# Value-edge sums reworked: full-height contraction with prebuilt slot matrices, rotated attention added last, rotated output stored in one DMA

A Trainium2 kernel in raw Bass, reviewed for correctness before it was run.

## The reference

~~~python
import numpy as np
import jax
import jax.numpy as jnp
def _softmax(x, axis=-1):
    return jax.nn.softmax(x, axis=axis)
def _gelu(x):
    return jax.nn.gelu(x, approximate=True)
def _silu(x):
    return jax.nn.silu(x)
def _sigmoid(x):
    return jax.nn.sigmoid(x)
def _layernorm(x, axis=-1, eps=1e-05):
    m = jnp.mean(x, axis=axis, keepdims=True)
    v = jnp.var(x, axis=axis, keepdims=True)
    return (x - m) / jnp.sqrt(v + eps)
def _scatter_add(tgt, idx, src, axis=0):
    return tgt.at[idx].add(src)
def _segment_sum(src, seg, n):
    return jax.ops.segment_sum(src, seg, n)
kernel_name = 'mk_metaformer_d1_conv_nchw256_r2_3c3033'
def setup_inputs(seed: int=0):
    np.random.seed(seed)
    _w = jnp.asarray
    def _rec_inputs():
        import jax
        import jax.numpy as jnp
        _gk = jax.random.key(seed)
        x = 1.167e-05 + 1 * jax.random.normal(jax.random.fold_in(_gk, 1), (1, 128, 40, 40), jnp.float32)
        return x
    x = _rec_inputs()
    def _L0_conv_setup():
        import jax, jax.numpy as jnp
        import numpy as np
        DIM = 128
        HEADS = 8
        SIZE = 40
        K = 17
        PAD = K // 2
        K2 = K * K
        def _unfold(img, k):
            B, C = (img.shape[0], img.shape[1])
            p = jax.lax.conv_general_dilated_patches(img, (k, k), (1, 1), 'VALID')
            return p.reshape(B, C * k * k, -1)
        key = jax.random.key(seed)
        ks = jax.random.split(key, 4)
        x = jax.random.normal(ks[0], (1, DIM, SIZE, SIZE), dtype=jnp.float32)
        w_qkv = jax.random.normal(ks[1], (3 * DIM, DIM), dtype=jnp.float32) * 0.05
        b_qkv = jnp.zeros((3 * DIM,), dtype=jnp.float32)
        w_proj = jax.random.normal(ks[2], (DIM, DIM), dtype=jnp.float32) * 0.05
        b_proj = jnp.zeros((DIM,), dtype=jnp.float32)
        return {'x': x, 'w_qkv': w_qkv, 'b_qkv': b_qkv, 'w_proj': w_proj, 'b_proj': b_proj}
    _L0_conv_all = _L0_conv_setup()
    _L0_conv_in = {k: v for k, v in _L0_conv_all.items() if k in ('w_qkv', 'b_qkv', 'w_proj', 'b_proj')}
    del _L0_conv_all
    def _L0_ffn_setup():
        import jax, jax.numpy as jnp
        import numpy as np
        NUM_EXPERTS = 8
        TOP_K = 2
        B, S, D = (8, 4096, 128)
        def _moe(tokens, router_w, w1, b1, w2, b2):
            N = tokens.shape[0]
            E = router_w.shape[0]
            logits = tokens.astype(jnp.float32) @ router_w.astype(jnp.float32).T
            probs = jax.nn.softmax(logits, axis=-1)
            rw, re = jax.lax.top_k(probs, TOP_K)
            if TOP_K > 1:
                rw = rw / jnp.maximum(rw.sum(-1, keepdims=True), 1e-12)
            rw = rw.astype(tokens.dtype)
            combine = jnp.zeros((N, E), tokens.dtype).at[jnp.arange(N)[:, None], re].set(rw)
            out = tokens
            for e in range(E):
                h = jax.nn.gelu(tokens @ w1[e] + b1[e], approximate=False)
                y = h @ w2[e] + b2[e]
                out = out + combine[:, e:e + 1] * y
            return out
        key = jax.random.key(seed)
        ks = jax.random.split(key, 4)
        scale = 1.0 / np.sqrt(D).astype(np.float32)
        return {'input_embeddings': jax.random.normal(ks[0], (B, S, D), jnp.float32), 'router_w': jax.random.normal(ks[1], (NUM_EXPERTS, D), jnp.float32) * scale, 'w1': jax.random.normal(ks[2], (NUM_EXPERTS, D, D), jnp.float32) * scale, 'b1': jnp.zeros((NUM_EXPERTS, D), jnp.float32), 'w2': jax.random.normal(ks[3], (NUM_EXPERTS, D, D), jnp.float32) * scale, 'b2': jnp.zeros((NUM_EXPERTS, D), jnp.float32)}
    _L0_ffn_all = _L0_ffn_setup()
    _L0_ffn_in = {k: v for k, v in _L0_ffn_all.items() if k in ('router_w', 'w1', 'b1', 'w2', 'b2')}
    del _L0_ffn_all
    return {'x': x, 'L0_conv_w_qkv': _L0_conv_in['w_qkv'], 'L0_conv_b_qkv': _L0_conv_in['b_qkv'], 'L0_conv_w_proj': _L0_conv_in['w_proj'], 'L0_conv_b_proj': _L0_conv_in['b_proj'], 'L0_ffn_router_w': _L0_ffn_in['router_w'], 'L0_ffn_w1': _L0_ffn_in['w1'], 'L0_ffn_b1': _L0_ffn_in['b1'], 'L0_ffn_w2': _L0_ffn_in['w2'], 'L0_ffn_b2': _L0_ffn_in['b2']}
def reference(x, L0_conv_w_qkv, L0_conv_b_qkv, L0_conv_w_proj, L0_conv_b_proj, L0_ffn_router_w, L0_ffn_w1, L0_ffn_b1, L0_ffn_w2, L0_ffn_b2):
    import jax
    import jax.numpy as jnp
    def _L0_conv_ref(x, w_qkv, b_qkv, w_proj, b_proj):
        import jax, jax.numpy as jnp
        import numpy as np
        DIM = 128
        HEADS = 8
        SIZE = 40
        K = 17
        PAD = K // 2
        K2 = K * K
        def _unfold(img, k):
            B, C = (img.shape[0], img.shape[1])
            p = jax.lax.conv_general_dilated_patches(img, (k, k), (1, 1), 'VALID')
            return p.reshape(B, C * k * k, -1)
        B, C, H, W = x.shape
        L = H * W
        c1 = C // HEADS
        scale = c1 ** (-0.5)
        m = jnp.ones((1, 1, H, W), dtype=x.dtype)
        m = jnp.pad(m, ((0, 0), (0, 0), (PAD, PAD), (PAD, PAD)))
        mask_w = _unfold(m, K).transpose(0, 2, 1)
        xt = x.reshape(B, C, L).transpose(0, 2, 1)
        qkv = xt @ w_qkv.T + b_qkv
        q, k, v = jnp.split(qkv, 3, axis=2)
        q = (q * scale).reshape(B, L, HEADS, c1).transpose(0, 2, 1, 3)
        def windows(t):
            img = t.transpose(0, 2, 1).reshape(B, C, H, W)
            img = jnp.pad(img, ((0, 0), (0, 0), (PAD, PAD), (PAD, PAD)))
            flat = _unfold(img, K)
            tw = flat.reshape(B, K2, C, L).transpose(0, 3, 1, 2)
            tw = tw.reshape(B, L, K2, HEADS, c1).transpose(0, 3, 1, 2, 4)
            return tw
        k_w = windows(k)
        v_w = windows(v)
        attn = jnp.einsum('bhnc,bhnlc->bhnl', q, k_w)
        attn = jax.nn.softmax(attn, axis=-1)
        attn = attn * mask_w[:, None]
        out = jnp.einsum('bhnl,bhnlc->bhnc', attn, v_w)
        out = out.transpose(0, 2, 1, 3).reshape(B, L, C)
        out = out @ w_proj.T + b_proj
        out = out.reshape(B, W, H, C).transpose(0, 3, 1, 2)
        return out
    def _L0_ffn_ref(input_embeddings, router_w, w1, b1, w2, b2):
        import jax, jax.numpy as jnp
        import numpy as np
        NUM_EXPERTS = 8
        TOP_K = 2
        B, S, D = (8, 4096, 128)
        def _moe(tokens, router_w, w1, b1, w2, b2):
            N = tokens.shape[0]
            E = router_w.shape[0]
            logits = tokens.astype(jnp.float32) @ router_w.astype(jnp.float32).T
            probs = jax.nn.softmax(logits, axis=-1)
            rw, re = jax.lax.top_k(probs, TOP_K)
            if TOP_K > 1:
                rw = rw / jnp.maximum(rw.sum(-1, keepdims=True), 1e-12)
            rw = rw.astype(tokens.dtype)
            combine = jnp.zeros((N, E), tokens.dtype).at[jnp.arange(N)[:, None], re].set(rw)
            out = tokens
            for e in range(E):
                h = jax.nn.gelu(tokens @ w1[e] + b1[e], approximate=False)
                y = h @ w2[e] + b2[e]
                out = out + combine[:, e:e + 1] * y
            return out
        b, s, d = input_embeddings.shape
        tokens = input_embeddings.reshape(b * s, d)
        return _moe(tokens, router_w, w1, b1, w2, b2).reshape(b, s, d)
    def _gn(v, G=32, eps=1e-05):
        B_, C_, H_, W_ = v.shape
        g = v.reshape(B_, G, C_ // G, H_, W_)
        m = jnp.mean(g, axis=(2, 3, 4), keepdims=True)
        s = jnp.var(g, axis=(2, 3, 4), keepdims=True)
        return ((g - m) / jnp.sqrt(s + eps)).reshape(v.shape)
    def _ln_c(v, eps=1e-06):
        m = jnp.mean(v, axis=1, keepdims=True)
        s = jnp.var(v, axis=1, keepdims=True)
        return (v - m) / jnp.sqrt(s + eps)
    def _ln_t(v, eps=1e-05):
        m = jnp.mean(v, axis=-1, keepdims=True)
        s = jnp.var(v, axis=-1, keepdims=True)
        return (v - m) / jnp.sqrt(s + eps)
    def _to_tokens(v):
        B_, C_, H_, W_ = v.shape
        return v.reshape(B_, C_, H_ * W_).transpose(0, 2, 1)
    def _from_tokens(t, like):
        B_, C_, H_, W_ = like.shape
        return t.transpose(0, 2, 1).reshape(B_, C_, H_, W_)
    x = x + _L0_conv_ref(_ln_c(x), L0_conv_w_qkv, L0_conv_b_qkv, L0_conv_w_proj, L0_conv_b_proj)
    t = _to_tokens(x)
    t = t + _L0_ffn_ref(_ln_t(t), L0_ffn_router_w, L0_ffn_w1, L0_ffn_b1, L0_ffn_w2, L0_ffn_b2)
    x = _from_tokens(t, x)
    return x
_drawn_inputs = setup_inputs
def setup_inputs(seed=0):
    import zlib
    import numpy as np
    out = dict(_drawn_inputs(seed))
    spreads = {'L0_conv_b_qkv': (0.0, 0.8),
     'L0_conv_b_proj': (0.0, 0.1),
     'L0_ffn_b1': (0.0, 0.326),
     'L0_ffn_b2': (0.0, 0.1)}
    factors = {}
    for name, (base, spread) in spreads.items():
        noise = np.random.default_rng([zlib.crc32(name.encode()), seed]).standard_normal(out[name].shape)
        drawn = base * np.exp(spread * noise) if base else spread * noise
        out[name] = jnp.asarray(drawn.astype(out[name].dtype))
    for name, factor in factors.items():
        out[name] = (out[name] * factor).astype(out[name].dtype)
    return out
~~~

## The kernel before

This version passed the check below.

Parts that the change does not touch are left out, as marked.

~~~python
from contextlib import ExitStack
import numpy as np
import concourse.bass as bass
from concourse import mybir
F32 = mybir.dt.float32
I32 = mybir.dt.int32
ALU = mybir.AluOpType
ACT = mybir.ActivationFunctionType
AX = mybir.AxisListType.X
C = 128
HEADS = 8
HC = C // HEADS
SZ = 40
L = SZ * SZ
K = 17
PAD = K // 2
K2 = K * K
PS = SZ + 2 * PAD
IMG = 3168
IMGP = PS + IMG
SLAB = (PS + 1) * K
NU = 9
FRONT, REAR = C - 1 - K, C - 1
GAP = REAR + FRONT
ZBUF = GAP + C * SLAB
NZK, NZV = 4, 4
SKEW = 1079
BIG = 1e30
Q = 400
NQ = L // Q
NB = 3
NC3 = 3 * C + K
KTW = NU * C + K
GW = 26
YP = SZ + 2 * 8 - 1
NCC = HC - 1
KH = SZ + 8
BOFF = 80
BW = 208
HB = C // 2
TKW = 216
NSPLIT = 4
KIMX = PS * (PS + 1)
NX = SZ + NCC - 1
GX = NX * (PS + 1)
GX0 = 21
XC = 4
NXC = SZ // XC
XE = XC * SZ
GROUPS = ((0, 4), (4, 8), (8, 12), (12, 15))
GIMG = (SZ - 1) * PS + SZ + NCC
TW = 32
NTW = C // TW
TS = TW // HC
NPS = TS + 1
PW, PL = 34, 8
PN = PL + PW * SZ + 4
NR = 23
E8 = 8
TT = 100
NT = L // TT
CT = Q // TT
PHASES = ((0,), (1,), (2, 3))
VGROUPS = 4
VD = (3, 3, 2, 2)
VQ = 8 * NCC
NATB = (7, 6, 7, 7)
PERMB = (0, 1, 2, 2)
CENB = (0, 1, 2, 7)
RNB = (4, 5, 4, 5)
SMALL = ((4, 0, 32), (1, 416, 424), (2, 400, 408))
COMBB = (4, 4, 2, 7)
YB = 3
NLINK = 17
# ... lines 75 to 79 left out
def consts():
# ... lines 81 to 105 left out
    t["cm"] = np.concatenate([inside(dx), inside(dx)[:, :1], inside(dx)[:, :1]], 1)
    t["hot_of"] = (p % 8)[:, None] == np.arange(8)[None]
    yy = np.arange(NR)[None] == (p // 8 + p % 8)[:, None]
    t["edge_y"] = np.stack([yy & (p % 8 == a)[:, None] for a in range(8)], 1)
    j = np.arange(NPS)[None, None] + TS * (p[:, None, None] // TW)
    yy = y[None, :, None]
    t["slot_o"] = (p[:, None, None] >= HC * (j - 1) + yy % HC) & (p[:, None, None] < HC * j + yy % HC)
    t["row_of"] = np.arange(NR)[None] == (p // 8 + p % 8)[:, None]
    t["head_of"] = head[:, None] == p[None] % 8
    t["unperm"] = (HC * (p % 8) + p // 8)[:, None] == p[None]
    t["perm"] = t["unperm"].T
    t["slot_of"] = (np.arange(56)[None] - 24) == head[:, None]
    t["iota"] = np.broadcast_to(np.arange(8) - 8, (C, 8))
    off, at, parts = 0, {}, []
    for n, a in t.items():
        a = np.asarray(a, np.float32).reshape(C, -1)
        at[n] = (off, a.shape[1])
        off += a.shape[1]
        parts.append(a)
    return at, np.ascontiguousarray(np.concatenate(parts, 1))
CAT, CTAB = consts()
def touched_tile(u, i):
    top = 8 * u + TS * i + NPS - 2
    ys = [y for y in range(SZ) if 8 * u + TS * i - GW <= y + y // HC <= top]
    return (ys[0], ys[-1] + 1) if ys else None
EDGES = [x for x in range(SZ) if not PAD <= x < SZ - PAD]
# ... lines 132 to 152 left out
def program(nc, x_in, wq_t, wqr_t, wk_t, wv_t, wp_t, bq_rot, bq_n, bkv, bproj, rw_t, w1, b1_t, w2, b2, ctab, out):
    with ExitStack() as ctx:
        def sb(name, cols, dt=F32):
            return ctx.enter_context(nc.sbuf_tensor(name, [C, cols], dt))
        def sem(name):
            return ctx.enter_context(nc.semaphore(name))
        def dram(name, n):
            return nc.dram_tensor(name, [n], F32, kind="Internal")
        def v(t, off, *dims, parts=C, p0=0):
            pitch = t[:].ap[0][0]
            return bass.AP(t[:].tensor, t[:].offset + p0 * pitch + off, [[pitch, parts]] + [list(d) for d in dims])
        def dv(t, off, *dims):
            return bass.AP(t[:].tensor, off, [list(d) for d in dims])
        con = sb("con", CTAB.shape[1])
        def cv(name, *dims, off=0, parts=C):
            o, n = CAT[name]
            return v(con, o + off, *(dims or [(1, n)]), parts=parts)
        kimg, vimg = sb("kimg", IMGP), sb("vimg", IMGP)
        xt, xln = sb("xt", 3 * NCC * SZ), sb("xln", NCC * XE)
        qrot, sbd = sb("qrot", SZ * YP), sb("sbd", SZ * YP)
        ebs = sb("ebs", L + 2 * NU * C)
        ebd, skb = ebs[:, 0:L], ebs[:, L:L + 2 * NU * C]
        wide = sb("wide", L + NX * SZ)
        frot = wide[:, 0:L]
        tok = frot
        att = [v(kimg, L + k * Q, (1, Q)) for k in range(NQ)]
        fin = [v(vimg, L + k * Q, (1, Q)) for k in range(NQ)]
        rn = [v(qrot, k * Q, (1, Q)) for k in range(NQ)]
        lg = wide[:, L:2 * L]
        dkx = wide[:, L:L + NX * SZ]
        qn = frot
        qb = [xln]
        qy = ebd
        den, rt = sb("den", SZ * NB), sb("rt", SZ * NB)
        uv = [sb(f"uv{i}", SLAB) for i in range(2)]
        sk = [skb[:, i * NU * C:(i + 1) * NU * C] for i in range(2)]
        zt = sb("zt", 3 * NU * C)
        slabs = sb("slabs", 2 * NU * C + 2 * KTW + 4 * 8 * KH + 2 * 8 * KH)
        kt = [slabs[:, i * KTW:(i + 1) * KTW] for i in range(2)]
        a0 = 2 * KTW
        sv = [slabs[:, a0 + i * NU * C:a0 + (i + 1) * NU * C] for i in range(2)]
# ... lines 194 to 226 left out
        ps = ctx.enter_context(nc.psum_tensor("ps", [C, 8 * 512], F32))
        def bank(b, *dims, off=0, parts=C, p0=0):
            return v(ps, 512 * b + off, *dims, parts=parts, p0=p0)
        kimd, vimd = dram("kimd", (C + 2 * HC + 1) * KIMX), dram("vimd", (C + 2 * HC) * IMGP)
        qd = dram("qd", C * L)
        zsl = dram("zsl", (NZK + NZV) * ZBUF + GAP)
        frd = dram("frd", 2 * C * L)
        combd = dram("combd", E8 * L)
        names = """x_in w_q w_kv w_late consts const_set zero_img zero_buf gaps_in
            mean_ready centred sq_ready var_ready std_ready rstd_ready rstd_spread normed
            k_ready v_ready k_copied v_copied qn_ready qn_copied qn_out
            bq_scaled qy_ready qy_copied qr_ready qr_copied
            kx_zero kx_copied kx_out vim_out vim_in dk_ready gv_ready qb_zero kmul kadd
            zslab zt_ready zt_copied
            qhalf_in slab_copied w_ready inj_ready kt_half kt_turned scores_done shifted exps pt_done mask_ready masked inner_out
            kh_zero kh_copied eb_red av_done o_used fd_ready
            late_mats rot_first rot_out eb_perm eb_out vprod vprod_late vused vused_late rden rexp_ready r_nat rn_out att_nat
            xb_ready cen_ready cen_sq cen_out cen_var cen_std cen_rstd rstd_wide tokens logit_ready route second
            comb_t comb_copied h_ready comb_out c_ready gelu_done weighted y_done y_evac s_ready out_sent""".split()
        S = {n: sem(n) for n in names}
        zstored = [sem(f"zstored{i}") for i in range(2)]
        zskewed = [sem(f"zskewed{i}") for i in range(2)]
        stored = [sem(f"stored{i}") for i in range(2)]
        skewv = [sem(f"skewv{i}") for i in range(2)]
        gk_in = [sem(f"gk_in{i}") for i in range(2)]
        q_in = [sem(f"q_in{i}") for i in range(2)]
        weights_in = [sem(f"weights_in{k}") for k in range(2, NQ)]
        nat_in = [sem(f"nat_in{k}") for k in range(NQ)]
        block = ctx.enter_context(nc.Block())
        ZORDER = (0, 1, 2, 3)
        RROWS = ((0, 16, 0), (9, 32, 16), (25, 40, 39))
        TURNED = []
# ... lines 259 to 266 left out
        def zrow(b):
            return b * ZBUF + GAP
        def store_slab(eng, b, src, done):
            eng.dma_start(dv(zsl, zrow(b), (SLAB, C), (1, SLAB)), src[:]).then_inc(done, 16)
        def load_skewed(eng, b, dst, off, done):
            eng.dma_start(v(dst, off, (1, SKEW)),
                          dv(zsl, zrow(b) - FRONT, (SLAB + 1, C), (1, SKEW))).then_inc(done, 16)
        def images_out(eng, img, d, done):
            eng.dma_start(dv(d, 0, (IMGP, C), (1, IMGP)), img[:]).then_inc(done, 16)
            eng.dma_start(dv(d, C * IMGP, (IMGP, 2 * HC), (1, IMGP)), v(img, 0, (1, IMGP), parts=2 * HC)).then_inc(done, 16)
        def images_in(eng, d, before, own, done):
            n = 8 * NCC
            eng.dma_start(v(before, 0, (1, GIMG), parts=n),
                          dv(d, (2 * HC + 1) * IMGP + 17 * PS + K + 1 - HC, (IMGP + 1, NCC), (HC * IMGP, 8), (1, GIMG))
                          ).then_inc(done, 16)
            eng.dma_start(v(own, 0, (1, GIMG), parts=n),
                          dv(d, K + 1 - HC, (IMGP + 1, NCC), (HC * IMGP, 8), (1, GIMG))).then_inc(done, 16)
        def edges_in(eng, part):
            a, n = ((0, GX0), (GX0, NX - GX0))[part]
            for dst, row in zip(gk[part], (2 * HC + 1, 0)):
                eng.dma_start(v(dst, 0, (1, n * (PS + 1)), parts=8 * NCC),
                              dv(kimd, row * KIMX + (K + 1 - HC + a) * (PS + 1), (KIMX + PS + 1, NCC), (HC * KIMX, 8),
                                 (1, n * (PS + 1)))).then_inc(gk_in[part], 16)
        def live(cc):
            return 8 * (NCC - cc)
        def vgroup(k, j):
            return sum(VD[:k]) + j
        def vlate(k, j):
            return sum(VGROUPS - n for n in VD[:k]) + j - VD[k]
        def members(j):
            return len(range(j, NCC, VGROUPS))
        def late_buf(n):
            return L * (n & 1)
        def weight_slab(k, e):
# ... lines 301 to 334 left out
        def _(sp):
# ... lines 336 to 357 left out
            def q_load(c, g):
# ... lines 359 to 363 left out
                for cc in range(*GROUPS[g]):
                    n = NCC - cc
                    sp.dma_start(v(qb[c & 1], cc * XE, (1, XE), parts=8 * n),
                                 dv(qd, cc * L + c * XE, (0, n), (HC * L, 8), (1, XE))).then_inc(q_in[c & 1], 16)
            zk_store(0)
            sp.wait_ge(S["kx_copied"], 1)
            sp.dma_start(dv(kimd, 0, (KIMX, C), (1, KIMX)), kx).then_inc(S["kx_out"], 16)
            sp.dma_start(dv(kimd, C * KIMX, (KIMX, 2 * HC + 1), (1, KIMX)), v(kx, 0, (1, KIMX), parts=2 * HC + 1)
                         ).then_inc(S["kx_out"], 16)
# ... lines 373 to 375 left out
            sp.wait_ge(S["qn_copied"], NQ)
            sp.dma_start(dv(qd, 0, (L, C), (1, L)), qn).then_inc(S["qn_out"], 16)
            zk_store(1)
            sp.wait_ge(S["kx_out"], 32)
# ... lines 380 to 422 left out
                    sp.wait_ge(S["kadd"], SZ)
                    for k in range(NQ):
                        sp.dma_start(xt[:, k * Q:(k + 1) * Q], x_in[:, k * Q:(k + 1) * Q]).then_inc(S["x_in"], 16)
                if i == SZ - 3:
                    sp.wait_ge(S["kt_turned"], 36)
                    sp.wait_ge(S["vim_out"], 32)
                    sp.wait_ge(S["kmul"], SZ)
                    images_in(sp, vimd, gv, gv_own, S["vim_in"])
            sp.wait_ge(S["gv_ready"], 1)
            sp.dma_start(v(w1s, 0, (C, E8), (1, C)), w1.rearrange("e d f -> d e f")).then_inc(S["w_late"], 16)
            sp.dma_start(v(w2s, 0, (C, E8), (1, C)), w2.rearrange("e d f -> d e f")).then_inc(S["w_late"], 16)
            def turn_out(a, z, done):
                for i in range(2):
                    sp.dma_start(dv(frd, i * C * L + a * Q, (L, C), (1, (z - a) * Q)), frot[:, a * Q:z * Q]).then_inc(done, 16)
            def turn_in(k):
                for y0, y1 in TURNED[k]:
                    r0 = K * y0 % C
                    sp.dma_start(v(sbd, y0 * SZ, (SZ, y1 - y0), (1, SZ)),
                                 dv(frd, r0 * L + y0 * SZ, (L, C), (K * L + SZ, y1 - y0), (1, SZ))).then_inc(nat_in[k], 16)
            sp.wait_ge(S["fd_ready"], SZ)
            turn_out(0, 1, S["rot_first"])
            turn_out(1, NQ, S["rot_out"])
            sp.wait_ge(S["inj_ready"], SZ)
            sp.wait_ge(S["rot_first"], 32)
            turn_in(0)
            sp.wait_ge(S["rot_out"], 32)
            for k in range(1, NQ):
                turn_in(k)
            def result(k):
                sp.wait_ge(S["y_evac"], k + 1)
                sp.dma_start(out[:, k * Q:(k + 1) * Q], fin[k]).then_inc(S["out_sent"], 16)
            result(0)
            sp.wait_ge(S["comb_copied"], NQ)
            sp.dma_start(dv(combd, 2 * Q, (L, E8), (1, 2 * Q)), v(pm[1], 0, (1, 2 * Q), parts=E8)
                         ).then_inc(S["comb_out"], 16)
            sp.wait_ge(S["comb_out"], 16)
            sp.wait_ge(S["vused_late"], vlate(NQ - 1, VGROUPS - 1) + 1)
            for k in range(2, NQ):
                sp.dma_start(v(slabs, (k - 2) * E8 * Q, (Q, E8), (1, Q)),
                             dv(combd, k * Q, (0, C), (L, E8), (1, Q))).then_inc(weights_in[k - 2], 16)
            for k in range(1, NQ):
                result(k)
            sp.wait_ge(S["out_sent"], 16 * NQ)
        @block.gpsimd
        def _(pool):
            gp = nc.gpsimd
            gp.memset(pm[0][:], 0.0).then_inc(S["zero_buf"], 1)
            gp.memset(kimg[:], 0.0).then_inc(S["zero_img"], 1)
            gp.memset(vimg[:], 0.0).then_inc(S["zero_img"], 1)
            pool.wait_ge(S["x_in"], 16 * NQ)
            pool.dma_start(con[:], ctab).then_inc(S["consts"], 16)
            gp.memset(pm[1][:], 0.0).then_inc(S["zero_buf"], 1)
            for i in range(2):
                gp.memset(sk[i][:], 0.0).then_inc(S["zero_buf"], 1)
            for i in range(2):
                gp.memset(v(sv[i], SKEW, (1, NU * C - SKEW)), 0.0).then_inc(S["zero_buf"], 1)
                gp.memset(v(kt[i], NU * C, (1, K)), 0.0).then_inc(S["zero_buf"], 1)
            gp.memset(qrot[:], 0.0).then_inc(S["zero_buf"], 1)
            gp.memset(sbd[:], 0.0).then_inc(S["zero_buf"], 1)
            pool.wait_ge(S["var_ready"], 1)
            gp.memset(kx, 0.0).then_inc(S["kx_zero"], 1)
            pool.wait_ge(S["qy_ready"], NQ)
            for i in range(2):
                gp.memset(qb[i][:], 0.0).then_inc(S["qb_zero"], 1)
            def spread(x):
                if x >= 2:
                    pool.wait_ge(S["scores_done"], NB * (x - 1))
                for dst, d0, a, n, b in bands(x):
                    gp.tensor_tensor(v((wb, wsplit)[dst][x & 1], TW * (a - d0), (2 * TW, n), (8, 4), (1, 8)),
                                     cv("band", (8, n), (K, 4), (1, 8), off=BOFF - 7 + x + 4 * a - HB * b),
                                     v((qrot, qhalf)[(a + b) & 1], x * YP + 4 * a, (8, n), (1, 4), (1, 8)), ALU.mult
                                     ).then_inc(S["w_ready"], 1)
            def boundary(x):
                pool.wait_ge(S["kadd"], x + 1)
                gp.tensor_tensor(v(inj[x & 1], 0, (8, KH), (1, 8)), cv("hot_of", (0, KH), (1, 8)),
                                 v(sbd, x * YP, (1, KH), (1, 8)), ALU.mult).then_inc(S["inj_ready"], 1)
            def mask(x):
                n = EDGES.index(x)
                if n >= 2:
                    pool.wait_ge(S["masked"], EDGES[n - 2] + 1)
                gp.tensor_tensor(v(mx[n & 1], 0, (SZ, 6), (1, SZ)), cv("rm", (SZ, 6), (1, SZ)),
                                 cv("cm", (SZ, 6), (0, SZ), off=x), ALU.mult).then_inc(S["mask_ready"], 1)
            def boundary_mul(x):
                c, xi = divmod(x, XC)
                pool.wait_ge(q_in[c & 1], 16 * NCC * (c // 2 + 1))
                if x >= 3:
                    pool.wait_ge(S["kadd"], x - 2)
                pool.wait_ge(S["kmul"], x)
                n = 8 * NCC
                gp.tensor_tensor(v(kprod[x % 3], 0, (1, NCC), (NCC, SZ), parts=n),
                                 v(qb[c & 1], xi * SZ, (XE, NCC), (1, SZ), parts=n),
                                 v(dkx, x * SZ, (SZ, NCC), (1, SZ), parts=n), ALU.mult).then_inc(S["kmul"], 1)
            pool.wait_ge(S["consts"], 16)
            pool.wait_ge(S["qr_copied"], NQ)
# ... lines 517 to 525 left out
            for i in range(SZ + 2):
                if i >= 1 and i + 1 < SZ:
                    pool.wait_ge(S["kt_turned"], i + 1)
                if 2 <= i + 1 < SZ:
                    spread(i + 1)
                if 2 <= i < SZ and not inner(i):
                    mask(i)
                if i + 3 < SZ:
                    boundary_mul(i + 3)
                if 2 <= i + 1 < SZ:
                    boundary(i + 1)
                if i == SZ - 1:
                    pool.wait_ge(S["vim_in"], 32)
                    gp.tensor_tensor(v(gv, 0, (1, GIMG), parts=8 * NCC), v(gv, 0, (1, GIMG), parts=8 * NCC),
                                     v(gv_own, 0, (1, GIMG), parts=8 * NCC), ALU.subtract).then_inc(S["gv_ready"], 1)
            def rexp_rows(k):
                if k == 0:
                    pool.wait_ge(S["rden"], 1)
                    pool.wait_ge(S["pt_done"], SZ)
                for g, lo, hi, at in rows_of(k):
                    last = gp.tensor_tensor(v(rexp, at, (SZ, hi - lo), (1, SZ)), v(rt, g, (0, hi - lo), (NB, SZ)),
                                            cv("row_of", (1, hi - lo), (0, SZ), off=lo - (HC * g - 7)), ALU.mult)
                last.then_inc(S["rexp_ready"], 1)
            def late_product(k, j):
                n, m = vlate(k, j), members(j)
                pool.wait_ge(S["eb_out"], k + 1)
                if n == 0:
                    pool.wait_ge(S["av_done"], SZ)
                    pool.wait_ge(S["gv_ready"], 1)
                if n >= 2:
                    pool.wait_ge(S["vused_late"], n - 1)
                src = v(scn, 2 * Q + k * Q, (0, m), (SZ, 10), (1, SZ), parts=VQ)
                gp.tensor_tensor(v(slabs, late_buf(n), (Q, m), (SZ, 10), (1, SZ), parts=VQ), src,
                                 v(gv, j + 10 * k * PS, (VGROUPS, m), (PS, 10), (1, SZ), parts=VQ), ALU.mult
                                 ).then_inc(S["vprod_late"], 1)
            def start_sum(k):
                pool.wait_ge(S["tokens"], k + 1)
# ... lines 563 to 572 left out
            for k in range(NQ):
                start_sum(k)
        def norm_scalar(act, n0, src, dst, eps):
            for k in range(NQ):
                act.wait_ge(S["centred"], n0 + k + 1)
# ... lines 578 to 771 left out
        def _(pe):
# ... lines 773 to 841 left out
            def turn_probs(x):
                if x >= 1:
                    pe.wait_ge(S["masked"], x)
                for g in range(NB):
                    pe.wait_ge(S["exps"], NB * x + g + 1)
# ... lines 847 to 859 left out
            def products(x):
                pe.wait_ge(S["masked"], x + 1)
                pe.wait_ge(skewv[x & 1], 16 * (x // 2 + 1))
                if x >= 1:
                    pe.wait_ge(S["o_used"], x)
                parts = [(u, i, *touched_tile(u, i)) for u in range(NU) for i in range(NTW) if touched_tile(u, i)]
                for u, i, a, z in parts:
# ... lines 867 to 873 left out
            def eb_rows(k):
                pe.wait_ge(S["eb_red"], SZ)
                pe.wait_ge(S["shifted"], NB * SZ)
                if k == 3:
                    pe.wait_ge(S["vprod"], vgroup(3, 0))
                for p in range(2):
                    last = mm(bank(PERMB[k], (1, Q)), cv("perm"), v(ebs, p * L + k * Q, (1, Q)), start=(p == 0), stop=(p == 1))
                last.then_inc(S["eb_perm"], 1)
            def rn_rows(k):
                pe.wait_ge(S["masked"], SZ)
                pe.wait_ge(S["rexp_ready"], k + 1)
                if k >= 2:
                    pe.wait_ge(S["rn_out"], k - 1)
                todo = rows_of(k)
                for n, (g, lo, hi, at) in enumerate(todo):
                    last = mm(bank(RNB[k], (1, SZ * (hi - lo)), off=SZ * (lo - 10 * k)), cv("head_of"),
                              v(rexp, at, (1, SZ * (hi - lo))), start=(n == 0), stop=(n == len(todo) - 1),
                              skip_group_check=True)
                last.then_inc(S["r_nat"], 1)
            def turned_back(k):
                if k < 2:
                    pe.wait_ge(S["masked"], SZ)
                    pe.wait_ge(S["o_used"], SZ)
                else:
                    pe.wait_ge(S["att_nat"], (1, 3)[k - 2])
                pe.wait_ge(nat_in[k], 16 * len(TURNED[k]))
                mm(bank(NATB[k], (1, Q)), cv("perm"), v(sbd, k * Q, (1, Q)), start=True, stop=False, skip_group_check=True)
            def vsum(k, j):
                late = j >= VD[k]
                if late:
                    n = vlate(k, j)
                    pe.wait_ge(S["vprod_late"], n + 1)
                else:
                    n = vgroup(k, j)
                    pe.wait_ge(S["vprod"], n + 1)
                for m in range(members(j)):
                    n8 = live(j + VGROUPS * m)
                    src = v(slabs, late_buf(n) + m * Q, (1, Q), parts=n8) if late else v(pr[n & 1], m * Q, (1, Q), parts=n8)
                    last = mm(bank(NATB[k], (1, Q), parts=TW, p0=TW * m), cv("slot_of", (1, TW), off=24 - 8 * j, parts=n8), src,
                              start=False, stop=(j + VGROUPS * (m + 1) >= HC - 1 and j >= 2), skip_group_check=True)
                last.then_inc(S["vused_late" if late else "vused"], 1)
            def x_part(k):
                pe.wait_ge(S["xb_ready"], 1)
                pe.wait_ge(S["late_mats"], 4)
                if k < 3:
                    pe.wait_ge(S["vprod"], (VD[0], VD[0] + VD[1], sum(VD))[k])
                else:
                    pe.wait_ge(S["att_nat"], NQ)
                mm(bank(CENB[k], (1, Q)), mmat[:], xt[:, k * Q:(k + 1) * Q], start=True, stop=False, skip_group_check=True)
            def att_part(k):
                pe.wait_ge(S["att_nat"], k + 1)
                mm(bank(CENB[k], (1, Q)), wpm[:], att[k], start=False, stop=True, skip_group_check=True
                   ).then_inc(S["cen_ready"], 1)
            def variance(k):
# ... lines 928 to 931 left out
                else:
                    pe.wait_ge(S["rn_out"], 3)
                for i in range(CT):
                    last = mm(bank(SMALL[p][0], (1, 1), off=SMALL[p][1] + CT * k + i - tiles_of(p)[0], parts=TT),
# ... lines 936 to 952 left out
            def up(k, e):
                t = E8 * k + e
                pe.wait_ge(S["tokens"], k + 1)
                if k == 0 and e == 1:
                    pe.wait_ge(S["rn_out"], NQ)
                if k == 0 and e >= 2:
                    pe.wait_ge(S["gelu_done"], e - 1)
# ... lines 960 to 965 left out
            def spread(k, e):
# ... lines 967 to 969 left out
                if t == 0:
                    pe.wait_ge(S["att_nat"], 2)
                elif e == 1:
                    pe.wait_ge(S["comb_copied"], k + 1)
# ... lines 974 to 991 left out
            def y_start(k):
                if k:
                    pe.wait_ge(S["y_evac"], k)
                pe.wait_ge(S["att_nat"], k + 1)
                mm(bank(YB, (1, Q)), wp[:], att[k], start=True, stop=False, skip_group_check=True)
            def y_bias(k):
# ... lines 998 to 1000 left out
            def down(k, e):
                t = E8 * k + e
                pe.wait_ge(S["weighted"], t + 1)
                mm(bank(YB, (1, Q)), v(w2s, e * C, (1, C)), hw[e & 1], start=False, stop=(e == E8 - 1),
                   skip_group_check=True).then_inc(S["y_done"], 1)
            for i in range(SZ + 2):
                if i < SZ:
# ... lines 1008 to 1010 left out
                    zturn(3)
                    pe.wait_ge(S["zt_copied"], 3 * NZK)
                if 0 <= i - 1 < SZ:
                    turn_probs(i - 1)
                if i == SZ + 1:
                    eb_rows(0)
                if 0 <= i - 2 < SZ:
                    products(i - 2)
            eb_rows(1)
            eb_rows(2)
            rn_rows(0)
            rn_rows(1)
            turned_back(0)
            vsum(0, 0)
            vsum(0, 1)
            turned_back(1)
            vsum(0, 2)
            vsum(0, 3)
            x_part(0)
            rn_rows(2)
            vsum(1, 0)
            att_part(0)
            vsum(1, 1)
            rn_rows(3)
            variance(0)
            vsum(1, 2)
            rstd_rows(0)
            logits(0)
            vsum(1, 3)
            pe.wait_ge(S["w_late"], 16 * 7)
            up(0, 0)
            up(0, 1)
            turned_back(2)
            vsum(2, 0)
            x_part(1)
            y_start(0)
            spread(0, 0)
            comb_rows(0)
            y_bias(0)
            spread(0, 1)
            def step(k, e):
                t = E8 * k + e + (3 if k else 2)
                if t < E8 * NQ and (k or t < E8):
                    up(t // E8, t % E8)
                down(k, e)
                if k < 2 and e + 2 < E8:
                    spread(k, e + 2)
            step(0, 0)
            att_part(1)
            vsum(2, 1)
            step(0, 1)
            variance(1)
            vsum(2, 2)
            step(0, 2)
            logits(1)
            rstd_rows(1)
            vsum(2, 3)
            step(0, 3)
            eb_rows(3)
            turned_back(3)
            step(0, 4)
            vsum(3, 0)
            vsum(3, 1)
            step(0, 5)
            vsum(3, 2)
            vsum(3, 3)
            step(0, 6)
            x_part(2)
            att_part(2)
            step(0, 7)
            x_part(3)
            att_part(3)
            for e in range(3):
                up(1, e)
            comb_rows(1)
            spread(1, 0)
            variance(2)
            variance(3)
            y_start(1)
# ... lines 1090 to 1106 left out
        def normalise(dve, n0, k, cen, dst):
            c = slice(k * Q, (k + 1) * Q)
            dve.wait_ge(S["rstd_spread"], n0 + k + 1)
            nc.vector.tensor_tensor(dst[:, c], cen[:, c], bank(4 + k, (1, Q)), ALU.mult).then_inc(S["normed"], 1)
        def norm_vector(dve, n0, src, cen, dst, chunks):
            for k in range(NQ):
                c = slice(k * Q, (k + 1) * Q)
                dve.wait_ge(S["mean_ready"], n0 + k + 1)
                nc.vector.tensor_tensor(cen[:, c], src[:, c], bank(k, (1, Q)), ALU.subtract).then_inc(S["centred"], 1)
            dve.wait_ge(S["std_ready"], n0 // NQ + 1)
            nc.vector.reciprocal(v(stat, NT, (1, NT), parts=TT), v(stat, 0, (1, NT), parts=TT)).then_inc(S["rstd_ready"], 1)
# ... lines 1118 to 1120 left out
        def _(dve):
# ... lines 1122 to 1128 left out
            dve.wait_ge(S["w_q"], 80)
            nc.vector.tensor_scalar(bqr[:], bqr[:], -HC ** -0.5, None, ALU.mult).then_inc(S["bq_scaled"], 1)
            dve.wait_ge(S["bq_scaled"], 1)
            dve.wait_ge(S["normed"], NQ)
            for k in range(NQ):
                dve.wait_ge(S["qn_ready"], k + 1)
                nc.vector.tensor_scalar(v(qn, 10 * k, (1, 10), (SZ, SZ)), bank(4 + k, (SZ, 10), (1, SZ)), bqn[:, 0:1],
                                        -HC ** -0.5, ALU.add, ALU.mult).then_inc(S["qn_copied"], 1)
            dve.wait_ge(S["k_copied"], NQ)
            dve.wait_ge(S["kx_zero"], 1)
            nc.vector.tensor_copy(v(kx, PAD * (PS + 1) + PAD + 1, (PS + 1, SZ), (1, SZ)),
                                  v(kimg, (PAD + 1) * PS + PAD, (1, SZ), (PS, SZ))).then_inc(S["kx_copied"], 1)
# ... lines 1141 to 1184 left out
            def weigh(x):
# ... lines 1186 to 1205 left out
                for a, n in ((0, HC), (2, 8)) if inner(x) else ((0, HC), (1, HC), (2, 8)):
                    last = tt(v(p_, PL + a * (HC * PW + 1), (PW, n), (8, 3), (1, 8)),
                              bank(3, (8, n), (512, 3), (1, 8), off=56 + 8 * HC * a),
                              mask(HC * a, (1, n), (SZ, 3), (0, 8)), ALU.mult)
                last.then_inc(S["masked"], 1)
            def pick_out(x):
                dve.wait_ge(S["av_done"], x + 1)
                if x >= 1:
                    dve.wait_ge(S["fd_ready"], x)
                tt(osel[:], bank(6, (1, NPS * SZ)), cv("slot_o"), ALU.mult).then_inc(S["o_used"], 1)
            def pick_sum(x):
                dve.wait_ge(S["o_used"], x + 1)
                nc.vector.tensor_reduce(v(frot, x, (SZ, SZ)), v(osel, 0, (NPS, SZ), (1, NPS)), AX, ALU.add
                                        ).then_inc(S["fd_ready"], 1)
            dve.wait_ge(S["consts"], 16)
            edge_difference(0)
            dve.wait_ge(S["dk_ready"], 1)
            dve.wait_ge(q_in[0], 16 * NCC)
            for x in range(2):
                n = 8 * NCC
                tt(v(kprod[x], 0, (1, NCC), (NCC, SZ), parts=n), v(qb[0], x * SZ, (XE, NCC), (1, SZ), parts=n),
                   v(dkx, x * SZ, (SZ, NCC), (1, SZ), parts=n), ALU.mult).then_inc(S["kmul"], 1)
            boundary_add(0)
            edge_difference(1)
            boundary_add(1)
            dve.wait_ge(S["kx_out"], 32)
            for i in range(2):
                nc.vector.memset(v(kh[i], KTW - C, (1, C), parts=HB, p0=HB), 0.0).then_inc(S["kh_zero"], 1)
            dve.wait_ge(S["kh_zero"], 2)
            turn(1)
            dve.wait_ge(S["k_ready"], NQ)
            dve.wait_ge(S["v_ready"], NQ)
            dve.wait_ge(S["w_late"], 80)
            tt(mmat[:], cv("ident", (1, C)), mean_w[:], ALU.subtract).then_inc(S["late_mats"], 1)
            nc.vector.tensor_reduce(epst[:, 2:3], wp[:], AX, ALU.add).then_inc(S["late_mats"], 1)
            dve.wait_ge(S["late_mats"], 2)
            nc.vector.tensor_scalar(epst[:, 3:4], epst[:, 2:3], -1.0 / C, None, ALU.mult).then_inc(S["late_mats"], 1)
            dve.wait_ge(S["late_mats"], 3)
            nc.vector.tensor_scalar(wpm[:], wp[:], epst[:, 3:4], None, ALU.add).then_inc(S["late_mats"], 1)
            def product(k, j):
                n = vgroup(k, j)
                dve.wait_ge(S["eb_out"], k + 1)
                if n == 0:
                    dve.wait_ge(S["gv_ready"], 1)
                if n >= 2:
                    dve.wait_ge(S["vused"], n - 1)
                tt(v(pr[n & 1], 0, (Q, VGROUPS), (SZ, 10), (1, SZ), parts=VQ),
                   bank(PERMB[k], (0, VGROUPS), (SZ, 10), (1, SZ), parts=VQ),
                   v(gv, j + 10 * k * PS, (VGROUPS, VGROUPS), (PS, 10), (1, SZ), parts=VQ), ALU.mult).then_inc(S["vprod"], 1)
            for i in range(SZ + 3):
                if i == SZ + 2:
# ... lines 1257 to 1261 left out
                    for g in range(NB):
                        shift(i, g)
                if i + 2 < SZ:
                    turn(i + 2)
                if 0 <= i - 1 < SZ:
                    weigh(i - 1)
                if i == SZ:
                    dve.wait_ge(S["exps"], NB * SZ)
                    nc.vector.reciprocal(rt[:], den[:]).then_inc(S["rden"], 1)
                if i + 2 < SZ:
                    boundary_add(i + 2)
            def attend(k):
                dve.wait_ge(S["vused_late"], vlate(k, VGROUPS - 1) + 1)
                dve.wait_ge(S["rn_out"], k + 1)
                tt(att[k], bank(NATB[k], (1, Q)), rn[k], ALU.mult).then_inc(S["att_nat"], 1)
            def rstd(p):
                t0, n = tiles_of(p)
                dve.wait_ge(S["cen_std"], p + 1)
                nc.vector.reciprocal(v(stat, NT + t0, (1, n), parts=TT), v(stat, t0, (1, n), parts=TT)
                                     ).then_inc(S["cen_rstd"], 1)
            def norm(k):
                dve.wait_ge(S["rstd_wide"], k + 1)
                tt(xln[:, k * Q:(k + 1) * Q], cen[k], bank(CENB[k], (1, Q)), ALU.mult).then_inc(S["tokens"], 1)
            count = [0]
            def link(ins, last=False):
                count[0] += 1
                ins.then_inc(S["route"], 1)
                if not last:
                    dve.wait_ge(S["route"], count[0])
            red = lambda o, i, op: nc.vector.tensor_reduce(o, i, AX, op)
            def rcol(p, i, wide=False):
                n = tiles_of(p)[1]
                return v(lg, 1400 + 60 * p + i * n, (1, n), *([(0, 8)] if wide else []), parts=TT)
# ... lines 1295 to 1382 left out
def kernel(x, L0_conv_w_qkv, L0_conv_b_qkv, L0_conv_w_proj, L0_conv_b_proj,
# ... lines 1384 to 1406 left out
    args = [nc.dram_tensor(n, list(a.shape), F32, kind="ExternalInput").ap() for n, a in arrays.items()]
    out = nc.dram_tensor("out", [C, L], F32, kind="ExternalOutput").ap()
# ... lines 1409 to 1412 left out
~~~

## The change

The value-correction matmuls contract over all 128 partitions with four prebuilt slot matrices. A new constant table zeroes the rows that do not belong to a channel, so the operands need no partition trimming. These sums now open each output bank's accumulation, and the un-permuted attention, which arrives by DMA, is added last, so the tensor engine can begin before that DMA lands. The two identical stores of the rotated output become one DMA with a repeated source.

~~~diff
--- before.py
+++ after.py
@@ -114,8 +114,9 @@
     t["head_of"] = head[:, None] == p[None] % 8
     t["unperm"] = (HC * (p % 8) + p // 8)[:, None] == p[None]
     t["perm"] = t["unperm"].T
     t["slot_of"] = (np.arange(56)[None] - 24) == head[:, None]
+    t["alive"] = p[:, None] // 8 < NCC - np.arange(HC)[None]
     t["iota"] = np.broadcast_to(np.arange(8) - 8, (C, 8))
     off, at, parts = 0, {}, []
     for n, a in t.items():
         a = np.asarray(a, np.float32).reshape(C, -1)
@@ -177,8 +178,9 @@
         tok = frot
         att = [v(kimg, L + k * Q, (1, Q)) for k in range(NQ)]
         fin = [v(vimg, L + k * Q, (1, Q)) for k in range(NQ)]
         rn = [v(qrot, k * Q, (1, Q)) for k in range(NQ)]
+        slots = [v(qrot, L + j * C, (1, C)) for j in range(VGROUPS)]
         lg = wide[:, L:2 * L]
         dkx = wide[:, L:L + NX * SZ]
         qn = frot
         qb = [xln]
@@ -239,9 +241,9 @@
             kx_zero kx_copied kx_out vim_out vim_in dk_ready gv_ready qb_zero kmul kadd
             zslab zt_ready zt_copied
             qhalf_in slab_copied w_ready inj_ready kt_half kt_turned scores_done shifted exps pt_done mask_ready masked inner_out
             kh_zero kh_copied eb_red av_done o_used fd_ready
-            late_mats rot_first rot_out eb_perm eb_out vprod vprod_late vused vused_late rden rexp_ready r_nat rn_out att_nat
+            late_mats slots_ready rot_first rot_out nat_done eb_perm eb_out vprod vprod_late vused vused_late rden rexp_ready r_nat rn_out att_nat
             xb_ready cen_ready cen_sq cen_out cen_var cen_std cen_rstd rstd_wide tokens logit_ready route second
             comb_t comb_copied h_ready comb_out c_ready gelu_done weighted y_done y_evac s_ready out_sent""".split()
         S = {n: sem(n) for n in names}
         zstored = [sem(f"zstored{i}") for i in range(2)]
@@ -431,10 +433,10 @@
             sp.wait_ge(S["gv_ready"], 1)
             sp.dma_start(v(w1s, 0, (C, E8), (1, C)), w1.rearrange("e d f -> d e f")).then_inc(S["w_late"], 16)
             sp.dma_start(v(w2s, 0, (C, E8), (1, C)), w2.rearrange("e d f -> d e f")).then_inc(S["w_late"], 16)
             def turn_out(a, z, done):
-                for i in range(2):
-                    sp.dma_start(dv(frd, i * C * L + a * Q, (L, C), (1, (z - a) * Q)), frot[:, a * Q:z * Q]).then_inc(done, 16)
+                sp.dma_start(dv(frd, a * Q, (L, C), (C * L, 2), (1, (z - a) * Q)),
+                             v(wide, a * Q, (0, 2), (1, (z - a) * Q))).then_inc(done, 16)
             def turn_in(k):
                 for y0, y1 in TURNED[k]:
                     r0 = K * y0 % C
                     sp.dma_start(v(sbd, y0 * SZ, (SZ, y1 - y0), (1, SZ)),
@@ -442,11 +444,11 @@
             sp.wait_ge(S["fd_ready"], SZ)
             turn_out(0, 1, S["rot_first"])
             turn_out(1, NQ, S["rot_out"])
             sp.wait_ge(S["inj_ready"], SZ)
-            sp.wait_ge(S["rot_first"], 32)
+            sp.wait_ge(S["rot_first"], 16)
             turn_in(0)
-            sp.wait_ge(S["rot_out"], 32)
+            sp.wait_ge(S["rot_out"], 16)
             for k in range(1, NQ):
                 turn_in(k)
             def result(k):
                 sp.wait_ge(S["y_evac"], k + 1)
@@ -479,9 +481,9 @@
                 gp.memset(v(kt[i], NU * C, (1, K)), 0.0).then_inc(S["zero_buf"], 1)
             gp.memset(qrot[:], 0.0).then_inc(S["zero_buf"], 1)
             gp.memset(sbd[:], 0.0).then_inc(S["zero_buf"], 1)
             pool.wait_ge(S["var_ready"], 1)
-            gp.memset(kx, 0.0).then_inc(S["kx_zero"], 1)
+            gp.memset(prb[:], 0.0).then_inc(S["kx_zero"], 1)
             pool.wait_ge(S["qy_ready"], NQ)
             for i in range(2):
                 gp.memset(qb[i][:], 0.0).then_inc(S["qb_zero"], 1)
             def spread(x):
@@ -534,8 +536,13 @@
                     boundary_mul(i + 3)
                 if 2 <= i + 1 < SZ:
                     boundary(i + 1)
                 if i == SZ - 1:
+                    for j in range(VGROUPS):
+                        gp.tensor_tensor(v(qrot, L + j * C, (TW, VGROUPS), (1, TW)),
+                                         cv("slot_of", (0, VGROUPS), (1, TW), off=24 - 8 * j),
+                                         cv("alive", (VGROUPS, VGROUPS), (0, TW), off=j), ALU.mult
+                                         ).then_inc(S["slots_ready"], 1)
                     pool.wait_ge(S["vim_in"], 32)
                     gp.tensor_tensor(v(gv, 0, (1, GIMG), parts=8 * NCC), v(gv, 0, (1, GIMG), parts=8 * NCC),
                                      v(gv_own, 0, (1, GIMG), parts=8 * NCC), ALU.subtract).then_inc(S["gv_ready"], 1)
             def rexp_rows(k):
@@ -890,28 +897,29 @@
                               v(rexp, at, (1, SZ * (hi - lo))), start=(n == 0), stop=(n == len(todo) - 1),
                               skip_group_check=True)
                 last.then_inc(S["r_nat"], 1)
             def turned_back(k):
-                if k < 2:
-                    pe.wait_ge(S["masked"], SZ)
-                    pe.wait_ge(S["o_used"], SZ)
-                else:
-                    pe.wait_ge(S["att_nat"], (1, 3)[k - 2])
                 pe.wait_ge(nat_in[k], 16 * len(TURNED[k]))
-                mm(bank(NATB[k], (1, Q)), cv("perm"), v(sbd, k * Q, (1, Q)), start=True, stop=False, skip_group_check=True)
+                mm(bank(NATB[k], (1, Q)), cv("perm"), v(sbd, k * Q, (1, Q)), start=False, stop=True, skip_group_check=True
+                   ).then_inc(S["nat_done"], 1)
             def vsum(k, j):
                 late = j >= VD[k]
                 if late:
                     n = vlate(k, j)
                     pe.wait_ge(S["vprod_late"], n + 1)
                 else:
                     n = vgroup(k, j)
                     pe.wait_ge(S["vprod"], n + 1)
+                pe.wait_ge(S["slots_ready"], VGROUPS)
+                if j == 0 and k < 2:
+                    pe.wait_ge(S["masked"], SZ)
+                    pe.wait_ge(S["o_used"], SZ)
+                elif j == 0:
+                    pe.wait_ge(S["att_nat"], (1, 3)[k - 2])
                 for m in range(members(j)):
-                    n8 = live(j + VGROUPS * m)
-                    src = v(slabs, late_buf(n) + m * Q, (1, Q), parts=n8) if late else v(pr[n & 1], m * Q, (1, Q), parts=n8)
-                    last = mm(bank(NATB[k], (1, Q), parts=TW, p0=TW * m), cv("slot_of", (1, TW), off=24 - 8 * j, parts=n8), src,
-                              start=False, stop=(j + VGROUPS * (m + 1) >= HC - 1 and j >= 2), skip_group_check=True)
+                    src = v(slabs, late_buf(n) + m * Q, (1, Q)) if late else v(pr[n & 1], m * Q, (1, Q))
+                    last = mm(bank(NATB[k], (1, Q), parts=TW, p0=TW * m), slots[j][:, TW * m:TW * (m + 1)], src,
+                              start=(j == 0), stop=False, skip_group_check=True)
                 last.then_inc(S["vused_late" if late else "vused"], 1)
             def x_part(k):
                 pe.wait_ge(S["xb_ready"], 1)
                 pe.wait_ge(S["late_mats"], 4)
@@ -1019,14 +1027,13 @@
             eb_rows(1)
             eb_rows(2)
             rn_rows(0)
             rn_rows(1)
-            turned_back(0)
             vsum(0, 0)
             vsum(0, 1)
-            turned_back(1)
             vsum(0, 2)
             vsum(0, 3)
+            turned_back(0)
             x_part(0)
             rn_rows(2)
             vsum(1, 0)
             att_part(0)
@@ -1036,12 +1043,12 @@
             vsum(1, 2)
             rstd_rows(0)
             logits(0)
             vsum(1, 3)
+            turned_back(1)
             pe.wait_ge(S["w_late"], 16 * 7)
             up(0, 0)
             up(0, 1)
-            turned_back(2)
             vsum(2, 0)
             x_part(1)
             y_start(0)
             spread(0, 0)
@@ -1064,17 +1071,18 @@
             step(0, 2)
             logits(1)
             rstd_rows(1)
             vsum(2, 3)
+            turned_back(2)
             step(0, 3)
             eb_rows(3)
-            turned_back(3)
             step(0, 4)
             vsum(3, 0)
             vsum(3, 1)
             step(0, 5)
             vsum(3, 2)
             vsum(3, 3)
+            turned_back(3)
             step(0, 6)
             x_part(2)
             att_part(2)
             step(0, 7)
@@ -1270,9 +1278,9 @@
                     nc.vector.reciprocal(rt[:], den[:]).then_inc(S["rden"], 1)
                 if i + 2 < SZ:
                     boundary_add(i + 2)
             def attend(k):
-                dve.wait_ge(S["vused_late"], vlate(k, VGROUPS - 1) + 1)
+                dve.wait_ge(S["nat_done"], k + 1)
                 dve.wait_ge(S["rn_out"], k + 1)
                 tt(att[k], bank(NATB[k], (1, Q)), rn[k], ALU.mult).then_inc(S["att_nat"], 1)
             def rstd(p):
                 t0, n = tiles_of(p)
~~~

## The check

The check is the build for the chip, then a run in the instruction-level simulator with its race detector on. The run must end, and the outputs must be finite and agree with the reference within bounds. The ways it can end:

A. it passes
B. a data race: two accesses to the same memory (SBUF, PSUM or DRAM) that nothing orders, a PSUM bank conflict among them
C. a semaphore race: a wait that different increments can meet, or an increment or clear that is not ordered with a wait and can change what the wait sees
D. deadlock or hang: instructions wait on each other for ever, whether the build finds the cycle, the simulator stops, or the run times out
E. NaN or inf turns up in an output or on the way
F. wrong values: finite, but they differ from the reference by more than the check allows
G. a read of memory that was never written or still holds another tile's data, or an access out of bounds
H. the build refuses the kernel: no space, an operand or instruction that the hardware rules do not allow, or a check of the builder such as low-precision accumulation
I. the chip stops the program with an error

## The review, before the run

**PSUM accumulation.**
- `vsum(k, 0)` now has `start=(j == 0)`. `members(0)` is 4 (channels 0, 4, 8, 12), so all four quadrants of `NATB[k]` are opened over 400 columns.
- The PSUM page of the Trainium skill gives the cleared region as one bank by the quadrants written, so the four starts do not clear one another.
- j = 3 has three members, but quadrant 3 is already open.
- `turned_back(k)` has `start=False` and follows `vsum(k, 3)` for every k. `j == 0` is never late, since every `VD` entry is at least 2.

**Bank reuse.**
- The `masked`, `o_used` and `att_nat` waits moved to `vsum(k, 0)`, now the first writer.
- Bank 7 serves k = 0, 2 and 3. k = 2 waits for `att_nat` 1 and k = 3 for `att_nat` 3.
- The new open intervals on banks 6 and 7 lie inside the old ones, except that a `turned_back` directly follows the last sum.
- `attend` waits `nat_done >= k + 1`, which comes after that final matmul.

**Deadlock.**
- `nat_done` rises directly after the `vsum` that `attend` used to wait for. The `nat_in` wait formerly came earlier in the PE stream.
- SP issues every `turn_in` before `result(0)`, so no new cycle appears.
- `slots_ready` gets four increments and is awaited at 4. Pool writes the slots before its `vim_in` wait.

**Slot storage.**
- `qrot` has 40*55 = 2200 columns. `rn` takes 0..1599 and the slots take 1600..2111.
- `spread(39)` starts at 39*55 = 2145, so it does not overlap.
- `spread(38)` covers 2090..2144 and does overlap. At i = 39, `mask(39)` waits `masked >= EDGES[13] + 1 = 38`. `weigh(37)` follows `turn_probs(37)`, which PE issues after the scores of column 38. Those reads are therefore finished.

**Slot contents.**
- `alive` is `p // 8 < 15 - cc`, which is `p < live(cc)`, the old trimming.
- Offsets j + 4m reach 15 in a 16-wide table. `slot_of` is read up to 24+32 = 56, its width.
- Output partition 32m + 8j + head is unchanged.

**Rows that are now read, where NaN times 0 would matter.**
- Products write partitions 0..119, and the matmul reads 128.
- For `pr`, the memset now covers `prb`. `kx` has 3192 columns and two `pr` buffers need 3200, so the wider memset fills the missing tail. This assumes `prb` is just those buffers.
- For late products, `slabs` columns 0..2799 lie in `kt[0]`, `kt[1]` and `sv[0]` (2338..3489).
- `kt` gets a zero tail, and `sv` is zeroed from `SKEW` up with a 128-partition load below that. PE already waited on both writers during scores and products.
- Rows `live(cc)`..119 hold finite products.

**Single store.**
- The source `(0, 2), (1, n)` and destination `(C*L, 2), (1, n)` agree in shape, and no destination element is named twice.
- It gives one increment of 16, and both SP waits drop to 16.

**Least trusted place.** The omitted lines matter most here.
- A remaining wait of 32 on `rot_out` would hang.
- Any buffer over `sbd`, `frot` or `qrot[1600:]` ordered only by the old, earlier `turned_back` would race. For per-chunk reuse, `att_nat` now follows `nat_done`, so that chain still holds. `turned_back(1)` also stays before `up(0, 0)`, which covers buffers first used in the expert steps.
- `turned_back(2)` and `turned_back(3)` now read `sbd` after some expert steps, so an alias there is the likeliest hidden fault.

**Build.** The table grows by 64 bytes per partition. A 128-row contraction needs no new kind of operand, and slicing an AP is already done with `frot`. Only the order of the fp32 sums changes.

Chances: A 86%, B 4%, C 1%, D 3%, E 1%, F 2%, G 1%, H 2%, I 0%.

Forecast: A

## The result

The version passed the check. It also gave the right result on a Trainium2 chip.

## An earlier try

An earlier version of this change read memory that it had not written, or went out of bounds:

~~~text
RuntimeError: Attempt to read data for sbuf tensor prb (id: 29) accessed memory that's partially uninitialized
~~~

From that version to this one:

~~~diff
--- before.py
+++ after.py
@@ -476,19 +476,19 @@
             gp.memset(pm[1][:], 0.0).then_inc(S["zero_buf"], 1)
             for i in range(2):
                 gp.memset(sk[i][:], 0.0).then_inc(S["zero_buf"], 1)
             for i in range(2):
                 gp.memset(v(sv[i], SKEW, (1, NU * C - SKEW)), 0.0).then_inc(S["zero_buf"], 1)
                 gp.memset(v(kt[i], NU * C, (1, K)), 0.0).then_inc(S["zero_buf"], 1)
             gp.memset(qrot[:], 0.0).then_inc(S["zero_buf"], 1)
             gp.memset(sbd[:], 0.0).then_inc(S["zero_buf"], 1)
             pool.wait_ge(S["var_ready"], 1)
-            gp.memset(kx, 0.0).then_inc(S["kx_zero"], 1)
+            gp.memset(prb[:], 0.0).then_inc(S["kx_zero"], 1)
             pool.wait_ge(S["qy_ready"], NQ)
             for i in range(2):
                 gp.memset(qb[i][:], 0.0).then_inc(S["qb_zero"], 1)
             def spread(x):
                 if x >= 2:
                     pool.wait_ge(S["scores_done"], NB * (x - 1))
                 for dst, d0, a, n, b in bands(x):
                     gp.tensor_tensor(v((wb, wsplit)[dst][x & 1], TW * (a - d0), (2 * TW, n), (8, 4), (1, 8)),
                                      cv("band", (8, n), (K, 4), (1, 8), off=BOFF - 7 + x + 4 * a - HB * b),
~~~

## Which parts matter

Each of these was run through the same check:

- the change without its part at lines 483 to 538 (from `gp.memset(kx, 0.0).then_inc(S["kx_zero"], 1)`) of the kernel before: deadlocked ("DeadlockException: Deadlock detected! / simulate(): machine quiescent with 12 timeline(s) still parked — deadlock: /   core 0 I-1093: parked on SemWait { wait: SyncWait { sync_type: semaphore, id: 171, ant_name: Some("vused_late"), wait_mode: sem_ge_imm, wait_value: Some(1), wait_reg: None }, receive_overhead_ns: 35 }")
- the change without its part at lines 894 to 1029 (from `if k < 2:`) of the kernel before: deadlocked ("DeadlockException: Deadlock detected! / simulate(): machine quiescent with 30 timeline(s) still parked — deadlock: /   core 0 I-1100: parked on SemWait { wait: SyncWait { sync_type: semaphore, id: 171, ant_name: Some("vused_late"), wait_mode: sem_ge_imm, wait_value: Some(2), wait_reg: None }, receive_overhead_ns: 35 }")

## Why

**Rows past 119.** The product buffers are written on `VQ` = 120 partitions, but `vsum` now reads 128, so rows 120 to 127 must have been written beforehand.

The DMA out of `kx` moves `KIMX` = 56 × 57 = 3192 columns. Two `pr` buffers of 4 × 400 take 3200. The old `gp.memset(kx, 0.0)` therefore leaves columns 3192 to 3199 of rows 120 to 127 unwritten.

The first read of them is in `vsum(0, 1)`: it uses `pr[1]`, and member 3 takes that buffer's last 400 columns. The earlier try failed with "sbuf tensor prb (id: 29) accessed memory that's partially uninitialized". The only difference from that try to this version is `gp.memset(prb[:], 0.0)`, so that line settles the point. The definitions of `prb`, `pr` and `kx` are left out, so the 8-column account is derived from the sizes.

**Rows that must not count.** `alive` holds `p[:, None] // 8 < NCC - np.arange(HC)[None]`, which is p < `live(cc)`, the old trimming. The other rows hold finite products or old data and meet a zero weight. A NaN there would survive the zero. For late products the rows come from `slabs`, columns 0 to 2799, in `kt` and `sv`; the pass shows that they were written.

**Slot matrices.** They occupy columns 1600 to 2111 of `qrot`, above `rn` (0 to 1599). `spread(38)` reads columns 2090 to 2144, which overlap. Before writing the slots, `mask(39)` waits for `masked` to reach `EDGES[13] + 1` = 38. That column's masking follows `turn_probs(37)`, which is behind the scores of column 38. `spread(39)` starts at column 2145.

The tensor engine waits with `pe.wait_ge(S["slots_ready"], VGROUPS)`, matched by four increments.

The run without lines 483 to 538 drops the four increments together with the memset and keeps the wait. The tensor engine stops at `vsum(0, 0)`, ahead of `vsum(0, 3)` in its stream, so `vused_late` stays 0. Among printed lines, the wait for 1 is Pool's `late_product(2, 2)`, where n = 2. This matches the printed park. The run says nothing about the memset alone.

**Bank accumulation.** `start=(j == 0)` opens all four quadrants of `NATB[k]`, since `members(0)` is 4. The Trainium skill's PSUM page says that a first matmul clears bits only over its bank and the quadrants it writes, so the four starts do not disturb one another. `turned_back(k)` follows `vsum(k, 3)` for every k and adds with `start=False`. Leaving `start=True` there would replace the sums with the rotated attention alone (not run).

The bank-reuse waits moved with the opener: `masked` and `o_used` for k < 2, and `att_nat` at 1 and 3 for the two later uses of bank 7.

**Completion signal.** `attend` waits for `nat_done`, raised by the last matmul into the bank. The run without lines 894 to 1029 keeps this wait but loses the increment. `attend(0)` then never runs. In the tensor engine's stream `att_part(0)` comes before `vsum(1, 3)` and waits for `att_nat`, so `vused_late` stays at 1. `late_product(2, 3)`, n = 3, waits for 2, as printed. Keeping the old `vused_late` wait would let `attend` read before the rotated part is added (not run).

**One store.** The destination `(L, C), (C * L, 2)` names each element once, and the source repeats through a step of 0. The skill's DMA page allows a repeated source. One increment of 16 meets waits of 16. A wait left at 32 would hang (not run).

**Not settled.** No run removes `alive`, moves a start flag alone or changes the store alone. Both deadlocks show only that the signals must travel with their waits.

## On a chip

The version also gave the right result on a Trainium2 chip, so for that run nothing about correctness is left open. A simulator pass alone leaves open what unwritten SBUF really holds, on which nothing is shown; for PSUM, the skill's PSUM page says that data and bits persist from earlier kernels, and `start=(j == 0)` guards against that.

## The review in hindsight

The forecast was right. The deciding step was "`kx` has 3192 columns and two `pr` buffers need 3200, so the wider memset fills the missing tail". The earlier try failed on exactly that tensor with the narrower memset. Tracing `nat_done` and `slots_ready` from increment to wait was the other useful step, and both runs with a part left out hang on those signals.

One small flaw: "`turned_back(2)` and `turned_back(3)` now read `sbd` after some expert steps" overstates what is new for chunk 3. The old order already had `turned_back(3)` after `step(0, 3)`, so its exposure grew only by `step(0, 4)` and `step(0, 5)`. For chunk 2 the remark is right: `turned_back(2)` moved from before `step(0, 0)` to after `step(0, 2)`. The review still rightly marked the omitted aliases as the place it could not close, and the passing race check closed it for this run.

## What to carry to other kernels

When a contraction is widened and the extra rows are cancelled by zero weights, check that every extra row and column has been written with finite values, comparing the exact width of the clearing view with the width of the reading views. A clear through a narrower alias of the same storage can miss a few columns, as the earlier try did. When the order of the matmuls into a bank changes, move the start flag and the bank-reuse waits to the new first writer, check that its matmuls open every quadrant that later ones add to, and move the reader's wait to the new last one. Move each increment together with its wait: both runs that kept a wait without its increment deadlocked.
